# A change to a kernel

A Trainium2 kernel in raw Bass. Each change is traced through the code before it is run; then its result is given, and at the end why.

## The inputs

From the reference program:

~~~python
kernel_name = 'mk_seq_postln_d1_jaxref_r8_bf8921'
_drawn_inputs = setup_inputs
def setup_inputs(seed: int=0):
    np.random.seed(seed)
    _w = jnp.asarray
    def _L0_attn_setup():
        import jax, jax.numpy as jnp
        import numpy as np
        DIM = 128
        HEADS = 16
        DIM_HEAD = 64
        key = jax.random.key(seed)
        ks = jax.random.split(key, 6)
        inner = HEADS * DIM_HEAD
        s = lambda fan_in: 1.0 / np.sqrt(fan_in)
        return {'x': jax.random.normal(ks[0], (4, 512, DIM), dtype=jnp.float32), 'W_qkv': jax.random.normal(ks[1], (DIM, inner * 3), dtype=jnp.float32) * s(DIM), 'W_f': jax.random.normal(ks[2], (DIM_HEAD, DIM_HEAD), dtype=jnp.float32) * s(DIM_HEAD), 'b_f': jax.random.normal(ks[3], (DIM_HEAD,), dtype=jnp.float32) * 0.01, 'W_out': jax.random.normal(ks[4], (inner, DIM), dtype=jnp.float32) * s(inner), 'b_out': jax.random.normal(ks[5], (DIM,), dtype=jnp.float32) * 0.01}
    _L0_attn_in = _L0_attn_setup()
    def _L0_ffn_setup():
        import jax, jax.numpy as jnp
        import numpy as np
        NUM_EXPERTS = 8
        TOP_K = 2
        key = jax.random.key(seed)
        ks = jax.random.split(key, 6)
        B, S, D, F = (2, 256, 128, 512)
        E = NUM_EXPERTS
        sd = 1.0 / np.sqrt(D)
        sf = 1.0 / np.sqrt(F)
        return {'x': jax.random.normal(ks[0], (B, S, D), dtype=jnp.float32), 'gate_w': jax.random.normal(ks[1], (E, D), dtype=jnp.float32) * sd, 'w1': jax.random.uniform(ks[2], (F, E, D), dtype=jnp.float32, minval=-sd, maxval=sd), 'b1': jax.random.uniform(ks[3], (E, F), dtype=jnp.float32, minval=-sd, maxval=sd), 'w2': jax.random.uniform(ks[4], (D, E, F), dtype=jnp.float32, minval=-sf, maxval=sf), 'b2': jax.random.uniform(ks[5], (E, D), dtype=jnp.float32, minval=-sf, maxval=sf)}
    _L0_ffn_in = _L0_ffn_setup()
    _d = {'L0_attn_x': _L0_attn_in['x'], 'L0_attn_W_qkv': _L0_attn_in['W_qkv'], 'L0_attn_W_f': _L0_attn_in['W_f'], 'L0_attn_b_f': _L0_attn_in['b_f'], 'L0_attn_W_out': _L0_attn_in['W_out'], 'L0_attn_b_out': _L0_attn_in['b_out'], 'L0_ffn_gate_w': _L0_ffn_in['gate_w'], 'L0_ffn_w1': _L0_ffn_in['w1'], 'L0_ffn_b1': _L0_ffn_in['b1'], 'L0_ffn_w2': _L0_ffn_in['w2'], 'L0_ffn_b2': _L0_ffn_in['b2']}
    _x0 = _d['L0_attn_x']
    _d['L0_attn_x'] = jax.random.normal(jax.random.fold_in(jax.random.key(seed), 1), (8, 512, 128), dtype=_x0.dtype)
    del _x0
    return _d
def setup_inputs(seed=0):
    import zlib
    import numpy as np
    out = dict(_drawn_inputs(seed))
    spreads = {}
    factors = {'L0_attn_b_f': 8.0, 'L0_attn_b_out': 4.464, 'L0_ffn_b1': 7.025, 'L0_ffn_b2': 4.959}
    for name, (base, spread) in spreads.items():
        noise = np.random.default_rng([zlib.crc32(name.encode()), seed]).standard_normal(out[name].shape)
        drawn = base * np.exp(spread * noise) if base else spread * noise
        out[name] = jnp.asarray(drawn.astype(out[name].dtype))
    for name, factor in factors.items():
        out[name] = (out[name] * factor).astype(out[name].dtype)
    return out
~~~

## The kernel

This version passes the check below. Parts that the changes do not touch are left out, as marked.

~~~python
from contextlib import ExitStack
import numpy as np
import concourse.bass as bass
from concourse import mybir
ALU = mybir.AluOpType
ACT = mybir.ActivationFunctionType
AX_X = mybir.AxisListType.X
F32 = mybir.dt.float32
F32R = mybir.dt.float32r
BF16 = mybir.dt.bfloat16
I32 = mybir.dt.int32
U32 = mybir.dt.uint32
ds = bass.ds
P = 128
D = 128
B, S = 8, 512
N = B * S
TILES = S // P
# ... lines 19 to 21 left out
E, F = 8, 512
FC = F // P
TOPK = 2
PIECES = TILES * TOPK
BLK = 256
NBLK = (N * TOPK + E * (BLK - 1)) // BLK
REGION = N + BLK
SAFE = 6
EARLY = -(-(SAFE * S * TOPK - E * (BLK - 1)) // BLK)
LATE = NBLK - EARLY
ERAS = (4, SAFE, B - 1, B)
def whole(batches):
    return (batches * S * TOPK + E * (BLK - 1)) // BLK
NEEDS = [max(EARLY + E, whole(4)) if g < 4 else whole(6) if g < 6 else whole(g + 1) for g in range(B)]
# ... lines 36 to 41 stand in the diff
XS_ROWS = E * REGION + BLK
NOWHERE = E * REGION
# ... lines 44 to 49 left out
W_ROW = F + FC + FC * D + D
_C = {}
_at = 0
for _name, _n in (("ident", P), ("tri", P), ("ones", P), ("mask", CH * 32), ("iota", E), ("dest", B * TILES * TOPK),
                  ("first", E), ("block", NBLK), ("step", 16), ("turn", len(ERAS) * E), ("take", 2), ("spread", HD)):
# ... lines 55 to 58 left out
def shape_constants():
    c = np.zeros((P, C_COLS), np.float32)
    def put(name, value):
        lo, hi = _C[name]
        value = np.asarray(value, np.float32).reshape(-1, hi - lo)
        c[:len(value) if len(value) > 1 else P, lo:hi] = value
# ... lines 65 to 74 left out
    turn = np.where(np.arange(len(ERAS) * E) % E == E - 1, 1 - E, 1)
# ... lines 76 to 82 left out
def program(nc, x, xT, wqkvT, wf, bf, wout, bout, gwT, w12, consts, out):
    ctx = ExitStack()
    with ctx:
        def sb(name, shape, dt=F32):
            return ctx.enter_context(nc.sbuf_tensor(name, shape, dt))
        def pb(name, shape, dt=F32):
            return ctx.enter_context(nc.psum_tensor(name, shape, dt))
        def sem(name):
            return ctx.enter_context(nc.semaphore(name))
        xs = nc.dram_tensor("expert_rows", [XS_ROWS, ROW], F32, kind="Internal").ap()
        ys = nc.dram_tensor("expert_results", [TOPK * N, D], F32, kind="Internal").ap()
        cst = sb("cst", [P, _C["spread"][0]])
        def con(name, rows=P):
            lo, hi = _C[name]
            return cst[0:rows, lo:hi]
        x_raw = sb("x_raw", [P, B * TILES, D])
        xT_raw = sb("xT_raw", [P, N])
        x1 = sb("x1", [P, B * TILES, D])
        wq_hi, wq_lo = sb("wq_hi", [P, HD], F32R), sb("wq_lo", [P, HD], F32R)
        wk_hi, wk_lo = sb("wk_hi", [P, HD], F32R), sb("wk_lo", [P, HD], F32R)
        vo = sb("vo", [P, H * D])
        xT_hi, xT_lo = sb("xT_hi", [P, S], F32R), sb("xT_lo", [P, S], F32R)
        x_hi, x_lo = sb("x_hi", [P, TILES, D], F32R), sb("x_lo", [P, TILES, D], F32R)
        k_hi, k_lo = sb("k_hi", [P, TILES, HD], F32R), sb("k_lo", [P, TILES, HD], F32R)
        q_act = sb("q_act", [P, CH, S])
        gm = sb("gm", [P, HD])
        mixed = sb("mixed", [P, CH, D])
# ... lines 110 to 116 stand in the diff
        bf_col = sb("bf_col", [P, 1])
        bout_col = sb("bout_col", [P, 1])
# ... lines 119 to 123 left out
        rn = sb("rn", [P, 2, S])
# ... lines 125 to 134 left out
        tope = sb("tope", [P, TILES, 8])
        den = sb("den", [P, 2, TILES])
        topf = sb("topf", [P, TILES, TOPK])
        hot = sb("hot", [P, TILES, TOPK, E])
        hot_sum = sb("hot_sum", [P, TILES + 1, E], BF16)
# ... lines 140 to 146 stand in the diff
        upto = sb("upto", [1, 5, E])
        run = [sb(f"run{i}", [1, 16 + len(ERAS) * E]) for i in range(2)]
# ... lines 149 to 153 left out
        jump = sb("jump", [1, len(ERAS) * E])
        endi = sb("endi", [1, E], I32)
        tab = sb("tab", [1, 3, NBLK])
        tabi = sb("tabi", [1, 2, NBLK], I32)
        wqkvT_sb = q_act[:, :, :].rearrange("p c s -> p (c s)")[:, 0:3 * HD].rearrange("p (c d) -> p c d", d=D)
        q_space = q_act[:, :, :].rearrange("p c s -> p (c s)")
        spread_raw = q_space[:, 3 * HD:4 * HD].rearrange("p (c d) -> p c d", d=P)
        woutd = x1[:, 0:2 * CH, :].rearrange("p (c a) d -> p c a d", a=2)
# ... lines 162 to 170 stand in the diff
        xrow = [space[:, 2 * u * ROW:2 * (u + 1) * ROW].rearrange("p (c d) -> p c d", d=ROW)
                for space, fit in ((kT_space, 7), (rn_space, ROW_SLOTS - 7)) for u in range(fit)]
        w_raw = [xT_raw[:, u * W_ROW:(u + 1) * W_ROW] for u in range(3)] + [
            x_raw[:, :, :].rearrange("p c d -> p (c d)")[:, u * W_ROW:(u + 1) * W_ROW] for u in range(SLOTS - 3)]
        w2_raw = [w[:, F + FC:W_ROW - D].rearrange("p (c n) -> p c n", c=FC) for w in w_raw]
        b2_bc = [w[:, None, W_ROW - D:].broadcast_to([P, 2, D]) for w in w_raw]
        x1_space = x1[:, :, :].rearrange("p c d -> p (c d)")
        pair = [space[:, i * TILES * TOPK * D:(i + 1) * TILES * TOPK * D].rearrange("p (t k d) -> p t k d", k=TOPK, d=D)
                for space, i in ((x1_space, 0), (x1_space, 1), (x1_space, 2), (x1_space, 3), (qn_space, 0), (qn_space, 1), (x1_space, 0), (x1_space, 1))]
# ... lines 180 to 185 left out
        psO_z = psO[:, :].rearrange("p (t d) -> p t d", d=D)
# ... lines 187 to 189 left out
        psY2 = [bank[:, 0:2 * D].rearrange("p (t d) -> p t d", d=D) for bank in (psG[:, 1, :], psS)]
# ... lines 191 to 194 left out
        in_c, in_fold, in_x0, in_x, in_small = (sem(n) for n in ("in_c", "in_fold", "in_x0", "in_x", "in_small"))
        cleared, zero_ready, filled = (sem(n) for n in ("cleared", "zero_ready", "filled"))
        cast, fold_pe, fold_hi, fold_lo, mean_pe, gwc_ready = (
            sem(n) for n in ("cast", "fold_pe", "fold_hi", "fold_lo", "mean_pe", "gwc_ready"))
        xT_h, xT_l, x_h, x_l = (sem(n) for n in ("xT_h", "xT_l", "x_h", "x_l"))
        kT_pe, kT_done, kr_pe, k_h, k_l, q_pe, q_done, g_pe, g_done, m_pe, m_first, m_second = (
            sem(n) for n in ("kT_pe", "kT_done", "kr_pe", "k_h", "k_l", "q_pe", "q_done", "g_pe", "g_done", "m_pe", "m_first", "m_second"))
        ksum_done, ks_done, n_pe, n_step, qn_done, o_pe, zT_done = (
            sem(n) for n in ("ksum_done", "ks_done", "n_pe", "n_step", "qn_done", "o_pe", "zT_done"))
        z_pe, l_pe, c_pe, st_step, ln_step, x1_done, route, exp_done, scattered, table = (
            sem(n) for n in ("z_pe", "l_pe", "c_pe", "st_step", "ln_step", "x1_done", "route", "exp_done", "scattered", "table"))
        e_x, e_w, e_out = ([sem(f"{n}{u}") for u in range(ROW_SLOTS)] for n in ("e_x", "e_w", "e_out"))
        e_T, e_Th, e_up, e_gelu, e_down, e_y0, e_y1, e_y = (
            sem(n) for n in ("e_T", "e_Th", "e_up", "e_gelu", "e_down", "e_y0", "e_y1", "e_y"))
        in_xr0, in_fold_q, in_fold_v, tab_step = (sem(n) for n in ("in_xr0", "in_fold_q", "in_fold_v", "tab_step"))
        r_h, r_l, bc_pe, in_spread, spread_ready = (sem(n) for n in ("r_h", "r_l", "bc_pe", "in_spread", "spread_ready"))
        warmed, ends, padded, filled_rows = sem("warmed"), sem("ends"), sem("padded"), sem("filled_rows")
        scattered_last, cleared_row = [sem(f"scattered{o}") for o in (B - 2, B - 1)], sem("cleared_row")
        f_in, f_out = ([sem(f"{n}{g}") for g in range(B)] for n in ("f_in", "f_out"))
        f_sum, f_stats, f_ln, f_norm, f_norm_dve = (sem(n) for n in ("f_sum", "f_stats", "f_ln", "f_norm", "f_norm_dve"))
        f_last = [sem(f"f_last{h}") for h in range(2)]
        N_STEPS, LN_STEPS, ST_STEPS, ROUTE_STEPS = 3, 12, 2 * TILES, 22
        TOP_AT, HOT_AT = 10, 13
        class Steps:
            def __init__(self, eng, which, done):
                self.eng, self.which, self.n = eng, which, done
            def __call__(self, ins):
                ins.then_inc(self.which, 1)
                self.n = self.n + 1
            def wait(self):
                self.eng.wait_ge(self.which, self.n)
        def wait_alone(eng, which, value):
            eng.wait_ge(which, value)
# ... lines 228 to 231 left out
        def _(sp):
            wqkv_v = wqkvT.rearrange("(c p) d -> p c d", p=P)
            sp.dma_start(wqkvT_sb[:, CH:2 * CH, :], wqkv_v[:, CH:2 * CH, :]).then_inc(in_fold, 16)
            sp.wait_ge(cleared, 1)
            for r in (0, DH):
                sp.dma_start(wfd[r:r + DH, r:r + DH], wf).then_inc(in_fold, 16)
            sp.dma_start(xT_raw[:, 0:S], xT[:, 0:S]).then_inc(in_x0, 16)
            sp.dma_start(wqkvT_sb[:, 0:CH, :], wqkv_v[:, 0:CH, :]).then_inc(in_fold_q, 16)
            x_v = x.rearrange("(t p) d -> p t d", p=P)
            sp.dma_start(wqkvT_sb[:, 2 * CH:, :], wqkv_v[:, 2 * CH:, :]).then_inc(in_fold_v, 16)
            sp.wait_ge(cleared, 2)
            wout_v = wout.rearrange("(c a p) n -> a p c n", a=2, p=DH)
            for a in range(2):
                sp.dma_start(woutd[DH * a:DH * a + DH, :, a, :], wout_v[a]).then_inc(in_fold_v, 16)
            sp.dma_start(x_raw[:, 0:TILES, :], x_v[:, 0:TILES, :]).then_inc(in_xr0, 16)
            sp.dma_start(spread_raw[:, :, :], consts[:, _C["spread"][0]:C_COLS].rearrange("p (c d) -> p c d", d=P)).then_inc(in_spread, 16)
            sp.dma_start(xT_raw[:, S:N], xT[:, S:]).then_inc(in_x, 16)
            sp.dma_start(x_raw[:, TILES:, :], x_v[:, TILES:, :]).then_inc(in_x, 16)
            sp.wait_ge(zero_ready, 2)
            sp.dma_start(xs[NOWHERE:NOWHERE + BLK, :].rearrange("(p f) c -> p f c", p=P), zeros[:, :, :]).then_inc(filled, 16)
            def load_weights(n):
                expert = sp.value_load(tabi[0:1, 0, n:n + 1], min_val=0, max_val=E - 1)
                sp.dma_start(w_raw[n % SLOTS], w12[ds(expert, 1), :, :].rearrange("a p n -> (a p) n")).then_inc(e_w[n % SLOTS], 16)
            def load_rows(n):
                first = sp.value_load(tabi[0:1, 1, n:n + 1], min_val=0, max_val=NOWHERE)
                sp.dma_start(xrow[n % ROW_SLOTS], xs[ds(first, BLK), :].rearrange("(c p) d -> p c d", p=P)).then_inc(e_x[n % ROW_SLOTS], 16)
            sp.wait_ge(table, 2)
            sp.wait_ge(scattered, 16 * TILES * TOPK * SAFE)
            for n in range(SLOTS):
                load_rows(n)
                load_weights(n)
            y_v = ys.rearrange("(p t k) d -> p t k d", p=P, k=TOPK)
            def fetch(g):
                wait_stored(NEEDS[g])
                if g >= 6:
                    sp.wait_ge(f_out[g - 6], 16)
                sp.dma_start(pair[g], y_v[:, g * TILES:(g + 1) * TILES, :, :]).then_inc(f_in[g], 16)
            def clear_end(ex):
                end = sp.value_load(endi[0:1, ex:ex + 1], min_val=ex * REGION, max_val=(ex + 1) * REGION - BLK)
                sp.dma_start(xs[ds(end, BLK), :].rearrange("(p f) c -> p (f c)", p=P),
                             zeros[:, :, :].rearrange("p f c -> p (f c)")).then_inc(padded, 16)
            def wait_stored(blocks_):
                for u in range(min(ROW_SLOTS, blocks_)):
                    sp.wait_ge(e_out[u], 32 * ((blocks_ - 1 - u) // ROW_SLOTS + 1))
            for n in range(SLOTS, NBLK):
                if 11 <= n < 15:
                    if n == 11:
                        sp.wait_ge(ends, 1)
                    for ex in (2 * (n - 11), 2 * (n - 11) + 1):
                        clear_end(ex)
                if n == EARLY:
                    sp.wait_ge(table, 4)
                    sp.wait_ge(filled, 16)
                    sp.wait_ge(padded, 16 * E)
                    for which in scattered_last:
                        sp.wait_ge(which, 16 * TILES * TOPK)
                if n >= ROW_SLOTS:
                    sp.wait_ge(e_out[n % ROW_SLOTS], 32 * (n // ROW_SLOTS))
                load_rows(n)
                sp.wait_ge(e_y, n - SLOTS + 1)
# ... lines 292 to 296 left out
            sp.wait_ge(f_out[1], 16)
            for h in range(2):
                at = slice((B - 1) * TILES + 2 * h, (B - 1) * TILES + 2 * h + 2)
                sp.dma_start(pair[B - 1][:, 2 * h:2 * h + 2, :, :], y_v[:, at, :, :]).then_inc(f_last[h], 16)
            sp.wait_ge(f_norm_dve, 2)
            sp.dma_start(out_v[:, B * TILES - 2:, :], pair[B - 1][:, 2:, 1, :]).then_inc(f_out[B - 1], 16)
            for g in range(B):
                sp.wait_ge(f_out[g], 16 if g < B - 1 else 32)
        @block.gpsimd
        def _(pool):
            pool.memset(wfd[:, :], 0.0).then_inc(cleared, 1)
            pool.memset(x1[:, 0:2 * CH, :], 0.0).then_inc(cleared, 1)
            def low(out_, full_, hi_):
                return pool.tensor_tensor(out_, full_, hi_.bitcast(F32), ALU.subtract)
            def scatter(o, pieces):
                if pieces[0] == 0:
                    pool.wait_ge(filled_rows, o + 1)
# ... lines 314 to 333 stand in the diff
            def store(n):
                pool.wait_ge(e_y, n + 1)
                u, r = n % SLOTS, n % ROW_SLOTS
# ... lines 337 to 345 stand in the diff
            mm = pe.matmul
            def three(outp, a_hi, a_lo, b_hi, b_lo, start=True, stop=True):
# ... lines 348 to 356 left out
            mm(psS[:, 0:E], con("ones"), gw[:, :], start=True, stop=True).then_inc(mean_pe, 1)
            pe.wait_ge(in_fold_q, 16)
            for c in range(CH):
                last = mm(psG[:, c // 4, c % 4 * P:(c % 4 + 1) * P], wqkvT_sb[:, c, :], wfd[:, :], start=True, stop=True)
# ... lines 361 to 367 stand in the diff
                        pe.wait_ge(fold_lo, 3)
                    last = mm((psO, psS, psG[:, 0, :], psG[:, 1, :])[cc // 2][:, cc % 2 * 256:(cc % 2 + 1) * 256],
# ... lines 370 to 372 left out
            def logits(p):
                pe.wait_ge(zT_done, p + 1)
                pe.wait_ge(route, ROUTE_STEPS * p)
                for j in range(TILES):
                    last = mm(psS_l[:, j, :], zT[:, j * P:(j + 1) * P], gwc[:, :], start=True, stop=True)
                last.then_inc(l_pe, 1)
                for j in range(TILES):
                    last = pe.transpose(psO_z[:, j, :], zT[:, j * P:(j + 1) * P], con("ident"))
                last.then_inc(z_pe, 1)
            def ranks(o):
                pe.wait_ge(route, ROUTE_STEPS * o + HOT_AT)
                mm(psS_c[:, :, :], tri_b[:, :], hot_sum[:, :, :], start=True, stop=False)
                for j in range(TILES):
                    last = mm(psS_c[:, j + 1:, :], ones_b[:, :], hot_sum[:, j:j + 1, :].broadcast_to([P, TILES - j, E]),
                              start=False, stop=j == TILES - 1)
                last.then_inc(c_pe, 1)
            def attention(b):
                cur, prev, old = b < B, 1 <= b <= B, b >= 2
# ... lines 391 to 423 left out
                def output(c):
                    if c == 0:
                        pe.wait_ge(m_first, b)
                        pe.wait_ge(x1_done, TILES * p)
# ... lines 428 to 449 left out
                def gram(h, tiles):
# ... lines 451 to 462 left out
                    if tiles[-1] == TILES - 1:
                        last.then_inc(g_pe, 1)
                def mix(half):
# ... lines 466 to 472 left out
                    last.then_inc(m_pe, 1)
# ... lines 474 to 508 left out
            def turn_rows(n):
# ... lines 510 to 514 left out
                for c in range(2):
                    last = pe.transpose(psX2[bank_of(n)][:, c * P:(c + 1) * P], xrow[n % ROW_SLOTS][:, c, 0:D], con("ident"))
                last.then_inc(e_T, 1)
# ... lines 518 to 536 left out
            for n in range(NBLK + 2):
# ... lines 538 to 540 left out
                    logits(B - 1)
                if 1 <= n <= NBLK:
# ... lines 543 to 549 stand in the diff
            def hi(out_, in_, func=ACT.Copy, **kw):
                return act.activation(out_, in_, func, **kw)
# ... lines 552 to 559 left out
            hi(xT_hi[:, :], xT_raw[:, 0:S]).then_inc(xT_h, 1)
            for i, (to, src) in enumerate(((wk_hi[:, 0:512], psA[:, 1, 0:512]), (wk_hi[:, 512:], psA[:, 1, 512:]),
                                           (wq_hi[:, :], psG[:, :, :].rearrange("p a s -> p (a s)")))):
                act.wait_ge(fold_pe, (1, 1, 2)[i])
                hi(to, src).then_inc(fold_hi, 1)
            def exponents(o):
# ... lines 566 to 577 stand in the diff
                    act.activation(x1[:, p * TILES + j, :], psO_z[:, j, :], ACT.Identity,
                                   bias=ln[:, 3, j:j + 1], scale=ln[:, 1, j:j + 1]).then_inc(x1_done, 1)
            def attention(b):
                cur, prev, old = b < B, 1 <= b <= B, b >= 2
                p, o = b - 1, b - 2
                def key(c):
# ... lines 584 to 588 left out
                    hi(kT[:, n % KT_SLOTS, :], bankA[c % 2], ACT.Relu, bias=bf_col[:, 0:1]).then_inc(kT_done, 1)
                def key_hi(c):
                    act.wait_ge(kr_pe, CH * b + c + 1)
                    if c == 0:
                        act.wait_ge(g_pe, 2 * b)
                    hi(k_hi[:, :, c * P:(c + 1) * P], bankA[2 + c % 2].rearrange("p (t d) -> p t d", d=P)).then_inc(k_h, 1)
                def query(c):
# ... lines 596 to 601 left out
                    hi(q_act[:, c, :], bankA[c % 4], ACT.Relu, bias=bf_col[:, 0:1]).then_inc(q_done, 1)
                if cur:
# ... lines 604 to 606 left out
                    act.wait_ge(g_pe, 2 * b)
                    hi(x_hi[:, :, :], x_raw[:, b * TILES:(b + 1) * TILES, :]).then_inc(x_h, 1)
                for c in range(CH):
                    if cur and c + 1 < CH:
                        key(c + 1)
                    if cur:
                        key_hi(c)
                    if old and c == 3:
                        exponents(o)
                    if old and c == 6:
                        fill(o)
                if cur:
                    for c in range(CH):
                        query(c)
                    if b == 0:
                        act.wait_ge(fold_pe, 5)
                        hi(vo[:, 1024:], psG[:, :, :].rearrange("p a s -> p (a s)")).then_inc(fold_hi, 1)
                if cur:
                    if prev:
                        first_norm(p)
                    if b + 1 < B:
                        if b == 0:
# ... lines 629 to 643 stand in the diff
            for b in range(B + 1):
                attention(b)
            act.activation(warm[:, 1:2], zeros[:, 0, 0:1], ACT.Gelu_apprx_tanh).then_inc(warmed, 1)
            def last_norm(g):
                act.wait_ge(f_ln, LN_STEPS * (1 if g < 4 else 2 if g < 6 else g - 3))
                some = TILES if g < B - 1 else 2
                for t in range(some):
                    i = g * TILES + t
                    act.activation(pair[g][:, t, 1, :], pair[g][:, t, 0, :], ACT.Identity,
                                   bias=ln[:, 3, i:i + 1], scale=ln[:, 1, i:i + 1]).then_inc(f_norm, 1)
# ... lines 654 to 664 left out
            for n in range(NBLK + 1):
                if n < NBLK:
                    act.wait_ge(e_T, n + 1)
                    if n >= 2:
                        act.wait_ge(e_up, FC * (n - 1))
                    v = n % 2
# ... lines 671 to 680 stand in the diff
            for g in range(3, B):
                last_norm(g)
        @block.vector
        def _(dve):
            def lo(out_, full_, hi_):
                return dve.tensor_tensor(out_, full_, hi_.bitcast(F32), ALU.subtract)
            def norm_steps(step, cols):
# ... lines 688 to 690 left out
                step(dve.tensor_scalar(y.bitcast(I32), v.bitcast(I32), -0.5, RSQRT_SEED, ALU.mult, ALU.add))
# ... lines 692 to 698 left out
                step.wait()
                step(dve.scalar_tensor_tensor(nb, mv[:, cols, 0], -1.0, y, ALU.mult, ALU.mult))
# ... lines 701 to 707 stand in the diff
            dve.wait_ge(cleared_row, 6)
            dve.wait_ge(in_c, 16)
            dve.tensor_copy(ones_b[:, :], con("ones")).then_inc(cast, 1)
            dve.tensor_copy(tri_b[:, :], con("tri")).then_inc(cast, 1)
            dve.tensor_copy(base[:, :], con("first")).then_inc(cast, 1)
# ... lines 713 to 719 left out
            dve.scalar_tensor_tensor(gwc[:, :], psS[:, 0:E], -1.0 / D, gw[:, :], ALU.mult, ALU.add).then_inc(gwc_ready, 1)
            first_ = con("first", 1)
# ... lines 722 to 724 left out
            def count(lo_, n):
                tb.wait()
                tb(dve.tensor_tensor(full[:, 0:n * E, :], hist[:, lo_:lo_ + n, :].rearrange("p r e -> p (r e)")[:, :, None].broadcast_to([1, n * E, 16]),
                                     con("step", 1)[:, None, :].broadcast_to([1, n * E, 16]), ALU.is_gt))
# ... lines 729 to 731 left out
            def running(pair, n, shifts):
                for i, by in enumerate(shifts):
                    old, new = pair[i % 2], pair[(i + 1) % 2]
                    tb(dve.tensor_tensor(new[:, 16:16 + n], old[:, 16:16 + n], old[:, 16 - by:16 - by + n], ALU.add))
                    tb.wait()
                return pair[len(shifts) % 2]
            def place_blocks(cum, n):
                eras = n // E
                tb(dve.scalar_tensor_tensor(at_row[:, 0:n].rearrange("p (a e) -> p a e", e=E), at_row[:, 0:n].rearrange("p (a e) -> p a e", e=E),
                                            float(BLK), first_[:, None, :].broadcast_to([1, eras, E]), ALU.mult, ALU.add))
                tb.wait()
# ... lines 743 to 754 stand in the diff
                tb(dve.tensor_reduce(tab[:, to, 0:n], scaled, AX_X, ALU.add))
                tb.wait()
            def write_table(lo_, n):
                tb(dve.scalar_tensor_tensor(tab[:, 2, 0:n], con("block", 1)[:, 0:n], float(BLK), tab[:, 1, 0:n], ALU.mult, ALU.add))
                tb.wait()
                dve.tensor_copy(tabi[:, 0, lo_:lo_ + n], tab[:, 0, 0:n]).then_inc(table, 1)
                dve.tensor_scalar(tabi[:, 1, lo_:lo_ + n], tab[:, 2, 0:n], at_row[:, 0:1], float(NOWHERE), ALU.add, ALU.min).then_inc(table, 1)
            def early_table(part):
                A, cum = run_e[0], run_e[0]
                if part == 0:
                    tb.wait()
                    tb(dve.tensor_scalar(hist[:, 0, :], hist[:, 2, :], -float(BLK - 1), None, ALU.add))
                    count(0, 3)
                    tb(dve.tensor_tensor(A[:, 16:16 + E], upto[:, 0, :], upto[:, 1, :], ALU.min))
                    tb.wait()
                    tb(dve.tensor_tensor(A[:, 16 + E:16 + 2 * E], upto[:, 0, :], A[:, 16:16 + E], ALU.subtract))
                if part == 1:
                    tb.wait()
                    running(run_e, 2 * E, (1, 2, 4, 8))
# ... lines 774 to 785 stand in the diff
                if part == 0:
                    count(3, 2)
                    tb(dve.tensor_scalar(taken[:, 1:], cum_e[:, 16:16 + 2 * E], float(EARLY), None, ALU.min))
                    tb(dve.tensor_tensor(run[0][:, 16 + E:16 + n], upto[:, 2:5, :].rearrange("p r e -> p (r e)"),
                                         upto[:, 1:4, :].rearrange("p r e -> p (r e)"), ALU.subtract))
                    tb(dve.tensor_copy(run[0][:, 16:16 + E], upto[:, 1, :]))
                    tb.wait()
                    tb(dve.tensor_tensor(share[:, :], taken[:, 1:], taken[:, 0:2 * E], ALU.subtract))
                    tb.wait()
                    tb(dve.tensor_tensor(run[0][:, 16:16 + 2 * E], run[0][:, 16:16 + 2 * E], share[:, :], ALU.subtract))
                if part == 1:
                    tb.wait()
                    cum = running(run, n, (1, 2, 4, 8, 16))
                    tb(dve.tensor_tensor(at_row[:, 0:E], share[:, 0:E], cum[:, 15:15 + E], ALU.subtract))
                    tb(dve.tensor_tensor(at_row[:, E:n], upto[:, 1:4, :].rearrange("p r e -> p (r e)"), cum[:, 15 + E:15 + n], ALU.subtract))
                    tb.wait()
                    tb(dve.tensor_tensor(at_row[:, E:2 * E], at_row[:, E:2 * E], share[:, E:], ALU.add))
# ... lines 803 to 813 stand in the diff
                    self.o, self.step = o, Steps(dve, route, ROUTE_STEPS * o + 1)
                def pick(self):
                    step = self.step
                    wait_alone(dve, step.which, step.n)
                    for j in range(TILES):
                        step(dve.max(top[:, j, :], logit[:, j, :]))
                    wait_alone(dve, step.which, step.n)
                    for j in range(TILES):
                        step(dve.max_index(topi[:, j, :], top[:, j, :], logit[:, j, :]))
                    step(dve.tensor_tensor(topd[:, :, :], top[:, :, :], top[:, :, 0:1].broadcast_to([P, TILES, 8]), ALU.subtract))
                def mark(self):
                    step = self.step
                    step.wait()
                    step(dve.tensor_copy(topf[:, :, :], topi[:, :, 0:TOPK]))
                    step.wait()
                    step(dve.tensor_tensor(hot[:, :, :, :].rearrange("p t k e -> p (t k) e"),
                                           con("iota")[:, None, :].broadcast_to([P, TILES * TOPK, E]),
                                           topf[:, :, :].rearrange("p t k -> p (t k)")[:, :, None].broadcast_to([P, TILES * TOPK, E]),
                                           ALU.is_equal))
                    step.wait()
                    step(dve.tensor_tensor(hot_sum[:, 0:TILES, :], hot[:, :, 0, :], hot[:, :, 1, :], ALU.add))
                def weigh(self):
                    step, o = self.step, self.o
                    dve.wait_ge(exp_done, o + 1)
                    step(dve.tensor_reduce(den[:, 0, :], tope[:, :, :], AX_X, ALU.add))
# ... lines 839 to 851 stand in the diff
                    dve.wait_ge(c_pe, o + 1)
                    step(dve.tensor_tensor(rank[:, :, :], psS_c[:, 0:TILES, :], base[:, None, :].broadcast_to([P, TILES, E]), ALU.add))
                    step.wait()
                    step(dve.tensor_tensor(base[:, :], base[:, :], psS_c[:, TILES, :], ALU.add))
                    step(dve.tensor_tensor(picked[:, :, :, :], hot[:, :, :, :],
                                           rank[:, :, None, :].broadcast_to([P, TILES, TOPK, E]), ALU.mult))
# ... lines 858 to 864 stand in the diff
                dve.wait_ge(z_pe, p + 1)
                st = Steps(dve, st_step, ST_STEPS * p)
                for j in range(TILES):
                    st(dve.bn_stats(stats[:, j, :], psO_z[:, j, :]))
                wait_alone(dve, st.which, st.n)
# ... lines 870 to 872 left out
            def scale_logits(p):
                norm_steps(Steps(dve, ln_step, LN_STEPS * p), slice(0, TILES))
                dve.wait_ge(ln_step, LN_STEPS * (p + 1))
                dve.wait_ge(l_pe, p + 1)
                dve.tensor_tensor(logit[:, :, :], psS_l, ln[:, 1, 0:TILES][:, :, None].broadcast_to([P, TILES, E]),
                                  ALU.mult).then_inc(route, 1)
            def attention(b):
                cur, prev, old = b < B, 1 <= b <= B, b >= 2
# ... lines 881 to 897 left out
                def mixed_second():
                    dve.wait_ge(m_pe, 2 * b + 2)
                    dve.wait_ge(o_pe, CH * b)
                    dve.tensor_copy(mixed[:, CH // 2:, :], bankA[3].rearrange("p (c d) -> p c d", d=D)).then_inc(m_second, 1)
                for c in range(CH):
                    if prev:
                        normalise(c)
                    if cur and c:
# ... lines 906 to 918 stand in the diff
                if b == 0:
                    dve.wait_ge(in_spread, 16)
# ... lines 921 to 929 left out
                if old:
                    router.place()
                if cur:
                    dve.wait_ge(ksum_done, CH // 2 * (b + 1))
# ... lines 934 to 942 stand in the diff
                    ns(dve.tensor_scalar(rn[:, 0, :], psG[:, 1, :], NORM_EPS, None, ALU.add))
                    ns.wait()
                    for h in range(2):
                        half = slice(h * S // 2, (h + 1) * S // 2)
                        ns(dve.reciprocal(rn[:, 1, half], rn[:, 0, half]))
# ... lines 948 to 953 stand in the diff
            def result(n):
                u, r = n % SLOTS, n % ROW_SLOTS
# ... lines 956 to 960 left out
                for c in range(2):
                    dve.scalar_tensor_tensor(yrow[u][:, c, :], yrow[u][:, c, :], xrow[r][:, c, D + 1:D + 2], xrow[r][:, c, 0:D],
                                             ALU.mult, ALU.add).then_inc((e_y1, e_y)[c], 1)
            def last_means(g, tiles, arrived):
# ... lines 965 to 971 left out
                wait_alone(dve, st.which, st.n)
# ... lines 973 to 977 left out
            last_router = Router(B - 1)
            for n in range(NBLK + 2):
                if n >= 2:
# ... lines 981 to 1000 stand in the diff
                    last_chain(*CHAIN_AT[n])
# ... lines 1002 to 1009 left out
def kernel(L0_attn_x, L0_attn_W_qkv, L0_attn_W_f, L0_attn_b_f, L0_attn_W_out, L0_attn_b_out,
# ... lines 1011 to 1015 left out
    x = np.asarray(L0_attn_x).reshape(N, D)
    w1 = np.transpose(np.asarray(L0_ffn_w1), (1, 2, 0))
    b1 = np.transpose(np.asarray(L0_ffn_b1).reshape(E, FC, P), (0, 2, 1))
    w2 = np.transpose(np.asarray(L0_ffn_w2).reshape(D, E, FC, P), (1, 3, 2, 0)).reshape(E, P, FC * D)
    b2 = np.broadcast_to(np.asarray(L0_ffn_b2)[:, None, :], (E, P, D))
    arrays = {
        "x": f(x), "xT": f(x.T), "wqkvT": f(np.asarray(L0_attn_W_qkv).T), "wf": f(L0_attn_W_f), "bf": f(L0_attn_b_f),
        "wout": f(L0_attn_W_out), "bout": f(L0_attn_b_out), "gwT": f(np.asarray(L0_ffn_gate_w).T),
        "w12": f(np.concatenate([w1, b1, w2, b2], axis=2)),
# ... lines 1025 to 1032 left out
~~~

## The check

Each version is built for the chip and then run in the instruction-level simulator with its race detector on. The run must end, and the outputs must be finite and agree with the reference within bounds. A version can fail by a data race, a semaphore race, a deadlock, NaN or inf, wrong values, a read of memory that it has not written, or a refusal by the build. The simulator fills memory that was never written with NaN and refuses most reads of bytes that still belong to an earlier tile.

## Change 1, to the kernel above

~~~diff
--- before.py
+++ after.py
@@ -36,6 +36,7 @@
 FETCH = {31: 0, 32: 1, 33: 2, 34: 3, 37: 4, 38: 5}
 STAT_AT = {31: 0, 32: 1, 33: 2, 35: 3, 37: 4, 38: 5, 40: 6}
 CHAIN_AT = {36: (0, 4), 39: (4, 6), 40: (6, 7)}
+PIECE_AT = {3: 0, 4: 1, 6: 2, 7: 3, 9: 4, 10: 5, 12: 6, 13: 7}
 NORM_AT = {37: 0, 38: 1, 39: 2}
 PAIRED = 8
 ROW = D + 4
@@ -110,7 +111,7 @@
         kT = sb("kT", [P, KT_SLOTS, S])
         ksum = sb("ksum", [P, CH])
         qn = sb("qn", [P, 4, S])
-        rows = sb("rows", [P, TILES, TOPK, ROW])
+        rows_2 = [sb(f"rows{i}", [P, TILES, TOPK, ROW]) for i in range(2)]
         zeros = sb("zeros", [P, BLK // P, ROW])
         warm = sb("warm", [P, 2])
         wfd = sb("wfd", [P, P])
@@ -140,7 +141,7 @@
         rank = sb("rank", [P, TILES, E])
         picked = sb("picked", [P, TILES, TOPK, E])
         posf = sb("posf", [P, TILES, TOPK])
-        pos = sb("pos", [P, TILES, TOPK], I32)
+        pos_2 = [sb(f"pos{i}", [P, TILES, TOPK], I32) for i in range(2)]
         base = sb("base", [P, E])
         hist = sb("hist", [1, 5, E])
         full = sb("full", [1, 3 * E, 16])
@@ -162,9 +163,8 @@
         zT = qn[:, 3, :]
         kT_space = kT[:, :, :].rearrange("p c s -> p (c s)")
         rn_space = rn[:, :, :].rearrange("p a s -> p (a s)")
-        past_e = [rn[0:1, a, :] for a in range(2)]
         qn_space = qn[:, :, :].rearrange("p a s -> p (a s)")
-        past_l = [qn_space[0:1, a * 704:(a + 1) * 704] for a in range(2)]
+        past = [qn_space[0:1, a * 704:(a + 1) * 704] for a in range(2)]
         rows_T = r_rest[:, :]
         hT = [q_space[:, v * FC * BLK:(v + 1) * FC * BLK].rearrange("p (c s) -> p c s", c=FC) for v in range(2)]
         yrow = [q_space[:, 2 * FC * BLK + 2 * u * D:2 * FC * BLK + 2 * (u + 1) * D].rearrange("p (c d) -> p c d", d=D) for u in range(SLOTS)]
@@ -314,20 +314,21 @@
                     pool.wait_ge(route, ROUTE_STEPS * (o + 1))
                 for i in pieces:
                     j, k = i // TOPK, i % TOPK
-                    pool.indirect_dma_start(xs, bass.IndirectOffsetOnAxis(ap=pos[:, j, k:k + 1], axis=0),
-                                            rows[:, j, k, :], None).then_inc(scattered if o < SAFE else scattered_last[o - SAFE], 16)
+                    pool.indirect_dma_start(xs, bass.IndirectOffsetOnAxis(ap=pos_2[o % 2][:, j, k:k + 1], axis=0),
+                                            rows_2[o % 2][:, j, k, :], None).then_inc(scattered if o < SAFE else scattered_last[o - SAFE], 16)
             pool.wait_ge(xT_h, 1)
             low(xT_lo[:, :], xT_raw[:, 0:S], xT_hi[:, :]).then_inc(xT_l, 1)
             for b in range(B + 1):
                 if b < B:
                     pool.wait_ge(x_h, b + 1)
                     low(x_lo[:, :, :], x_raw[:, b * TILES:(b + 1) * TILES, :], x_hi[:, :, :]).then_inc(x_l, 1)
-                if b == B:
-                    pool.wait_ge(m_pe, 2 * B)
-                if b >= 3:
+                if 3 <= b < B:
                     scatter(b - 3, range(TILES, PIECES))
                 if b >= 2:
-                    scatter(b - 2, range(TILES if b < B else PIECES))
+                    scatter(b - 2, range(TILES))
+                if b == B - 1:
+                    pool.wait_ge(g_pe, 2 * b + 1)
+                    scatter(b - 2, range(TILES, PIECES))
                 if b + 1 < B:
                     pool.wait_ge(xT_h, b + 2)
                     low(xT_lo[:, :], xT_raw[:, (b + 1) * S:(b + 2) * S], xT_hi[:, :]).then_inc(xT_l, 1)
@@ -337,9 +338,12 @@
                 for c in range(2):
                     pool.indirect_dma_start(ys, bass.IndirectOffsetOnAxis(ap=xrow[r][:, c, D:D + 1].bitcast(I32), axis=0),
                                             yrow[u][:, c, :], None, bounds_check=TOPK * N - 1, oob_is_err=False).then_inc(e_out[r], 16)
+            for n in range(2):
+                pool.wait_ge(e_T, n + 1)
+                scatter(B - 2, (TILES + 2 * n, TILES + 2 * n + 1))
             for n in range(NBLK):
-                if 5 <= n < 5 + PIECES:
-                    scatter(B - 1, (n - 5,))
+                if n in PIECE_AT:
+                    scatter(B - 1, (PIECE_AT[n],))
                 store(n)
         @block.tensor
         def _(pe):
@@ -361,7 +365,7 @@
             last.then_inc(fold_pe, 1)
             def fold_values():
                 pe.wait_ge(in_fold_v, 48)
-                pe.wait_ge(cast, 5)
+                pe.wait_ge(cast, 6)
                 pe.wait_ge(gwc_ready, 1)
                 for cc in range(CH):
                     if cc == 4:
@@ -543,7 +547,7 @@
                     first_layer(n - 1)
                 if n >= 2:
                     second_layer(n - 2)
-                if n == 6:
+                if n == 4:
                     ranks(B - 1)
         @block.scalar
         def _(act):
@@ -566,12 +570,10 @@
                 act.wait_ge(route, ROUTE_STEPS * o + TOP_AT)
                 act.activation(tope[:, :, :], topd[:, :, :], ACT.Exp).then_inc(exp_done, 1)
             def fill(o):
-                if o == B - 1:
-                    act.wait_ge(scattered_last[0], 16 * TILES * TOPK)
-                else:
-                    act.wait_ge(scattered, 16 * TILES * TOPK * o)
+                if o >= 2:
+                    act.wait_ge(scattered, 16 * TILES * TOPK * (o - 1))
                 act.wait_ge(x1_done, TILES * (o + 1))
-                hi(rows[:, :, :, 0:D], x1[:, o * TILES:(o + 1) * TILES, None, :].broadcast_to([P, TILES, TOPK, D]), scale=0.5).then_inc(filled_rows, 1)
+                hi(rows_2[o % 2][:, :, :, 0:D], x1[:, o * TILES:(o + 1) * TILES, None, :].broadcast_to([P, TILES, TOPK, D]), scale=0.5).then_inc(filled_rows, 1)
             def first_norm(p):
                 act.wait_ge(ln_step, LN_STEPS * (p + 1))
                 for j in range(TILES):
@@ -629,15 +631,17 @@
                             act.wait_ge(in_x, 32)
                         act.wait_ge(q_pe, CH * (b + 1))
                         hi(xT_hi[:, :], xT_raw[:, (b + 1) * S:(b + 2) * S]).then_inc(xT_h, 1)
-                    for h in range(2):
+                    def gram_copy(h):
                         act.wait_ge(g_pe, 2 * b + h + 1)
                         if h == 0:
                             act.wait_ge(m_pe, 2 * b)
                         hi(gm[:, h * 512:(h + 1) * 512], psG[:, h, :]).then_inc(g_done, 1)
+                    gram_copy(0)
                     act.wait_ge(n_step, N_STEPS * (b + 1))
                     act.wait_ge(r_l, b)
                     hi(r_hi[:, :], rn[:, 1, :]).then_inc(r_h, 1)
                     hi(r_rest[:, :], rn[:, 1, :], scale=con("take")[:, 1:2]).then_inc(r_h, 1)
+                    gram_copy(1)
                     act.wait_ge(m_pe, 2 * b + 1)
                     act.wait_ge(o_pe, CH * b)
                     hi(mixed[:, 0:CH // 2, :], bankA[2].rearrange("p (c d) -> p c d", d=D)).then_inc(m_first, 1)
@@ -671,10 +675,11 @@
                     hi(rows_T[:, v * BLK:(v + 1) * BLK], psX2[bank_of(n)], scale=2.0).then_inc(e_Th, 1)
                 if n >= 1:
                     gelu(n - 1)
+                if n == 1:
+                    first_norm(B - 1)
+                if n == 2:
+                    exponents(B - 1)
                 if n == 3:
-                    first_norm(B - 1)
-                if n == 4:
-                    exponents(B - 1)
                     fill(B - 1)
                 if n in NORM_AT:
                     last_norm(NORM_AT[n])
@@ -701,7 +706,8 @@
             dve.memset(zeros[:, :, :], 0.0).then_inc(zero_ready, 1)
             dve.wait_ge(zero_ready, 1)
             dve.memset(zeros[:, :, D:D + 1].bitcast(I32), 65535).then_inc(zero_ready, 1)
-            dve.memset(rows[:, :, :, :], 0.0).then_inc(cast, 1)
+            for rows_ in rows_2:
+                dve.memset(rows_[:, :, :, :], 0.0).then_inc(cast, 1)
             dve.memset(hot_sum[:, :, :], 0.0).then_inc(cast, 1)
             for t_ in (*run, *run_e, taken, jump):
                 dve.memset(t_[:, :], 0.0).then_inc(cleared_row, 1)
@@ -743,12 +749,12 @@
                 tb(dve.tensor_tensor(jump[:, 0:n - 1], at_row[:, 1:n], at_row[:, 0:n - 1], ALU.subtract))
                 if eras > 2:
                     tb(dve.tensor_scalar(jump[:, n - 1:n], at_row[:, n - 1:n], -1.0, float(NOWHERE), ALU.mult, ALU.add))
-            def gone(past, cum, n, k):
+            def gone(cum, n, k):
                 table_ = past[0][:, 0:n * k].rearrange("p (n k) -> p n k", k=k)
                 tb(dve.tensor_tensor(table_, cum[:, None, 16:16 + k].broadcast_to([1, n, k]),
                                      con("block", 1)[:, 0:n, None].broadcast_to([1, n, k]), ALU.is_le))
                 tb.wait()
-            def summed(past, to, by, n, k):
+            def summed(to, by, n, k):
                 table_, scaled = (past[i][:, 0:n * k].rearrange("p (n k) -> p n k", k=k) for i in range(2))
                 tb(dve.tensor_tensor(scaled, table_, by[:, None, 0:k].broadcast_to([1, n, k]), ALU.mult))
                 tb.wait()
@@ -774,12 +780,12 @@
                 if part == 2:
                     tb(dve.tensor_scalar(at_row[:, 0:E], cum[:, 15:15 + E], -1.0, None, ALU.mult))
                     tb(dve.tensor_tensor(at_row[:, E:2 * E], upto[:, 1, :], cum[:, 15 + E:15 + 2 * E], ALU.subtract))
-                    gone(past_e, cum, EARLY, 2 * E)
+                    gone(cum, EARLY, 2 * E)
                     place_blocks(cum, 2 * E)
                 if part == 3:
-                    summed(past_e, 0, con("turn", 1), EARLY, 2 * E)
+                    summed(0, con("turn", 1), EARLY, 2 * E)
                 if part == 4:
-                    summed(past_e, 1, jump, EARLY, 2 * E)
+                    summed(1, jump, EARLY, 2 * E)
                     write_table(0, EARLY)
             def late_table(part):
                 n, cum_e = len(ERAS) * E, run_e[0]
@@ -803,11 +809,11 @@
                     tb.wait()
                     place_blocks(cum, n)
                 if part == 2:
-                    gone(past_l, run[1], LATE, n)
+                    gone(run[1], LATE, n)
                 if part == 3:
-                    summed(past_l, 0, con("turn", 1), LATE, n)
+                    summed(0, con("turn", 1), LATE, n)
                 if part == 4:
-                    summed(past_l, 1, jump, LATE, n)
+                    summed(1, jump, LATE, n)
                     write_table(EARLY, LATE)
             class Router:
                 def __init__(self, o):
@@ -839,13 +845,11 @@
                     step.wait()
                     step(dve.reciprocal(den[:, 1, :], den[:, 0, :]))
                     step.wait()
-                    if o == B - 1:
-                        dve.wait_ge(scattered_last[0], 16 * TILES * TOPK)
-                    else:
-                        dve.wait_ge(scattered, 16 * TILES * TOPK * o)
-                    step(dve.tensor_tensor(rows[:, :, :, D + 1], tope[:, :, 0:TOPK],
+                    if o >= 2:
+                        dve.wait_ge(scattered, 16 * TILES * TOPK * (o - 1))
+                    step(dve.tensor_tensor(rows_2[o % 2][:, :, :, D + 1], tope[:, :, 0:TOPK],
                                            den[:, 1, :][:, :, None].broadcast_to([P, TILES, TOPK]), ALU.mult))
-                    step(dve.tensor_copy(rows[:, :, :, D].bitcast(I32),
+                    step(dve.tensor_copy(rows_2[o % 2][:, :, :, D].bitcast(I32),
                                          con("dest")[:, o * TILES * TOPK:(o + 1) * TILES * TOPK].rearrange("p (t k) -> p t k", k=TOPK)))
                 def place(self):
                     step, o = self.step, self.o
@@ -858,7 +862,7 @@
                     step.wait()
                     step(dve.tensor_reduce(posf[:, :, :], picked[:, :, :, :], AX_X, ALU.add))
                     step.wait()
-                    step(dve.tensor_copy(pos[:, :, :], posf[:, :, :]))
+                    step(dve.tensor_copy(pos_2[o % 2][:, :, :], posf[:, :, :]))
                     if o + 1 in ERAS:
                         remember(1 + ERAS.index(o + 1))
             def means(p):
@@ -906,13 +910,11 @@
                         key_lo(c - 1)
                     if cur and c % 2:
                         column_sums(c // 2)
-                    if b == B and c < 5:
-                        early_table(c)
-                    if old and c == (1 if cur else 5):
+                    if old and c == 1:
                         router.pick()
-                    if old and c == (2 if cur else 6):
+                    if old and c == 2:
                         router.mark()
-                    if old and c == (5 if cur else 7):
+                    if old and c == 5:
                         router.weigh()
                 if cur:
                     key_lo(CH - 1)
@@ -934,9 +936,14 @@
                     dve.wait_ge(n_pe, b)
                     dve.tensor_tensor(ksd[:, :, :], con("mask").rearrange("p (c h) -> p c h", h=QUAD),
                                       ksum[:, :, None].broadcast_to([P, CH, QUAD]), ALU.mult).then_inc(ks_done, 1)
+                if b == B - 1:
+                    early_table(0)
+                    early_table(1)
                 if cur and prev:
                     means(p)
                     scale_logits(p)
+                if b == B - 1:
+                    early_table(2)
                 if cur:
                     dve.wait_ge(n_pe, b + 1)
                     ns = Steps(dve, n_step, N_STEPS * b)
@@ -948,6 +955,9 @@
                     dve.wait_ge(r_h, 2 * b + 2)
                     dve.scalar_tensor_tensor(r_hl[:, :], r_hi[:, :].bitcast(F32), con("take")[:, 0:1], r_rest[:, :],
                                              ALU.mult, ALU.add).then_inc(r_l, 1)
+                    if b == B - 1:
+                        early_table(3)
+                        early_table(4)
                     mixed_second()
             for b in range(B + 1):
                 attention(b)
@@ -981,20 +991,18 @@
                     result(n - 2)
                 if n == 0:
                     means(B - 1)
+                    scale_logits(B - 1)
                 if n == 1:
-                    scale_logits(B - 1)
-                if n == 2:
                     last_router.pick()
+                    last_router.mark()
                 if n == 3:
-                    last_router.mark()
-                if n == 5:
                     last_router.weigh()
-                if n == 6:
+                if n == 4:
                     last_router.place()
                     last_router.step.wait()
                     dve.tensor_copy(endi[:, :], base[0:1, :]).then_inc(ends, 1)
-                if 7 <= n < 12:
-                    late_table(n - 7)
+                if 5 <= n < 10:
+                    late_table(n - 5)
                 if n in STAT_AT:
                     last_means(STAT_AT[n], range(TILES), f_in[STAT_AT[n]])
                 if n in CHAIN_AT:
~~~

### Trace

1. Hunks in order.
- `PIECE_AT`: block numbers at which batch 7's scatter pieces are issued.
- `rows` and `pos` become pairs indexed by `o % 2`.
- `past_e` in `rn` goes; `past` in `qn_space` serves both tables.
- Pool: the scatter schedule changes, with new waits on `g_pe` and `e_T`.
- PE: `cast` count 5 to 6; `ranks(B - 1)` from n=6 to n=4.
- ACT: `fill` waits for `scattered` two batches back; `gram_copy(1)` moves behind the `r_hi` and `r_rest` writes; `first_norm`, `exponents` move earlier.
- DVE: two memsets; `gone` and `summed` lose an argument; `weigh` has the wait of `fill`; `early_table` moves to b=7; last router and late table move earlier.

2. Counts and space. `cast` gets two row memsets, `hot_sum`, `ones_b`, `tri_b` and `base`: 6, matching `pe.wait_ge(cast, 6)`. `rows_2` adds 4·2·132·4 = 4224 bytes per partition and `pos_2` a small tile. The printed large buffers come to roughly 170 KiB; some allocations are left out, so no full total can be formed.

3. Scatter coverage. Pool at b=2 issues o=0 pieces 0..3; at b=3 o=0 pieces 4..7, then o=1 pieces 0..3. At b=7 it issues o=4 pieces 4..7, o=5 pieces 0..3, waits `g_pe` 15, then o=5 pieces 4..7. At b=8 it issues o=6 pieces 0..3, and the two `e_T` steps issue (4,5) and (6,7). `PIECE_AT` has eight entries for o=7. Every piece is issued once, so SP's `16 * TILES * TOPK * SAFE` = 768 is reached without any o=6 increment.

4. Does `past` in `qn` overwrite live data at b=7? EARLY is ceil(4104/256) = 17, so `gone` writes 17·16 = 272 columns from 0 and `summed` 272 from 704, in slots 0 and 1. `zT` is slot 3, columns 1536 up. `early_table(2)` follows `scale_logits(p)`, which waits `l_pe`; `logits(p)` itself waits `zT_done`, behind the outputs that read `qn`, and the Trainium skill's tensor page says matmuls complete in program order. `summed` ends with `tb.wait()` before the next batch's `normalise`. Late: 22·32 = 704 per half, ending at 1408. These ranges are safe.

5. Is the early table's input there? At b=7, `router.place()` for o=5 runs first; o+1 = 6 is in ERAS at index 1, so `remember(2)` fills the row that `early_table(0)` reads. That order closes it, apart from `remember`'s own left-out body.

6. Does the moved tail deadlock? DVE n=0 gives `scale_logits`, n=1 `pick` and `mark`; ACT n=2 exponents wait route +10, which is 1+4+4+1. DVE weighs at n=3 and places at n=4, when PE runs `ranks`, whose wait was met by `mark` at n=1. Pool at n=3 waits for `filled_rows` 8 and route 176 before store(3); ACT n=3 and DVE n=4 supply them. DVE n=4 runs only `result(2)` first, needing PE's second layer 2 and no later store. No printed cycle appears.

7. ACT's second gram copy now follows a wait on `n_step`. `psG[:, 1, :]` carries both that gram half and the normaliser sums. Whether the PE's normaliser matmul waits for `g_done` of half 1 is in left-out lines. If it did, this would hang; nothing printed shows it.

8. Do the new `scattered` waits name the right DMAs? The removed form was `act.wait_ge(scattered, 16 * TILES * TOPK * o)`. Scatter of o cannot start before `filled_rows` o+1, so that value was the total of every increment that could exist then. The new form is `act.wait_ge(scattered, 16 * TILES * TOPK * (o - 1))`, to free `rows_2[o % 2]` from batch o-2.

9. Run o=2, at b=4. ACT waits 128, meant as the eight DMAs of o=0. Pool at b=3 has issued o=0 pieces 4..7 and, as soon as `filled_rows` 2 and route 44 are met, o=1 pieces 0..3; at b=4 o=1 pieces 4..7 are issued ahead of scatter 2. All use `.then_inc(scattered if o < SAFE else ...)`. Sixteen DMAs can therefore contribute up to 256 toward the value 128.

10. Is scatter 1 ordered behind completion of scatter 0 by anything? `fill(1)` has no scattered wait, since `if o >= 2`; `weigh` for o=1 has none either. Scatter 1 waits only for `filled_rows` and `route`. Pool's issue order is not completion order: the Trainium skill's DMA page says completion is not ordered across the 16 engines, and that two in-flight DMAs sharing a semaphore can let a threshold pass on the later DMA's early increments.

11. A middle and the last trip: o=4 waits 384 while o=3's DMAs may be in flight beside o=2's. o=6 waits 640, but `g_pe` permits all of o=5 to be issued at b=7, so 768 can be pending. `scatter(5)` required `fill(5)`, whose wait 512 targets o=3, so o=4 is not shown finished. For o=7 the wait is 768, the full total on that semaphore, and exact. Thus o=2..6 are ambiguous in both `fill` and `weigh`.

12. Consequence: a read of `rows_2[0]` by a slow piece of o=0 may still be pending when ACT or DVE overwrites it for o=2, and likewise `pos_2`. This data race follows from the ambiguous wait; the wait itself is the root. The kernel elsewhere uses per-slot `e_x`, `e_out`, `scattered_last` and `f_last`, but that does not alter the count here.

13. Weighing: the certain structural fault is the `scattered` threshold, reachable first at o=2 on ACT or DVE, which different DMAs' increments can meet. The data race on `rows_2` is its shadow. The hidden gram order is a lesser hang risk. The forecast is a semaphore race report, with a pass left possible only if same-queue scatters are treated as completing in order.

Verdict before the run: it fails with a semaphore race (chance of passing: 17 in 100).

### Result

The version failed with a semaphore race.

~~~text
SemaphoreRace: DVE (I-6477) waits for semaphore $145 scattered >= 128, which can be met by Pool (I-1463) (incremented it to 16), Pool (I-1466) (incremented it to 32), Pool (I-1469) (incremented it to 48), Pool (I-1472) (incremented it to 64), Pool (I-1479) (incremented it to 80), Pool (I-1482) (incremented it to 96), Pool (I-1485) (incremented it to 112), Pool (I-1488) (incremented it to 128) and also by Pool (I-1493) (incremented it to 144), Pool (I-1496) (incremented it to 160), Pool (I-1499) (incremented it to 176), Pool (I-1502) (incremented it to 192), Pool (I-1509) (incremented it to 208), Pool (I-1512) (incremented it to 224), Pool (I-1515) (incremented it to 240), Pool (I-1518) (incremented it to 256): on hardware the wait may pass after either.
~~~

## Trying a fix

Steps 8 to 11 found this fault. DVE's `weigh` for o=2 waits `scattered` >= 128, meant for batch 0's eight Pool DMAs ending at I-1488, but batch 1's eight, I-1493 to I-1518, can also meet it. Each parity of `rows_2` needs its own count.

~~~diff
--- before.py
+++ after.py
@@ -211,4 +211,5 @@
         warmed, ends, padded, filled_rows = sem("warmed"), sem("ends"), sem("padded"), sem("filled_rows")
         scattered_last, cleared_row = [sem(f"scattered{o}") for o in (B - 2, B - 1)], sem("cleared_row")
+        scattered_2 = [scattered, sem("scattered_odd")]
         f_in, f_out = ([sem(f"{n}{g}") for g in range(B)] for n in ("f_in", "f_out"))
         f_sum, f_stats, f_ln, f_norm, f_norm_dve = (sem(n) for n in ("f_sum", "f_stats", "f_ln", "f_norm", "f_norm_dve"))
@@ -257,5 +258,6 @@
                 sp.dma_start(xrow[n % ROW_SLOTS], xs[ds(first, BLK), :].rearrange("(c p) d -> p c d", p=P)).then_inc(e_x[n % ROW_SLOTS], 16)
             sp.wait_ge(table, 2)
-            sp.wait_ge(scattered, 16 * TILES * TOPK * SAFE)
+            for which in scattered_2:
+                sp.wait_ge(which, 16 * TILES * TOPK * (SAFE // 2))
             for n in range(SLOTS):
                 load_rows(n)
@@ -316,5 +318,5 @@
                     j, k = i // TOPK, i % TOPK
                     pool.indirect_dma_start(xs, bass.IndirectOffsetOnAxis(ap=pos_2[o % 2][:, j, k:k + 1], axis=0),
-                                            rows_2[o % 2][:, j, k, :], None).then_inc(scattered if o < SAFE else scattered_last[o - SAFE], 16)
+                                            rows_2[o % 2][:, j, k, :], None).then_inc(scattered_2[o % 2] if o < SAFE else scattered_last[o - SAFE], 16)
             pool.wait_ge(xT_h, 1)
             low(xT_lo[:, :], xT_raw[:, 0:S], xT_hi[:, :]).then_inc(xT_l, 1)
@@ -572,5 +574,5 @@
             def fill(o):
                 if o >= 2:
-                    act.wait_ge(scattered, 16 * TILES * TOPK * (o - 1))
+                    act.wait_ge(scattered_2[o % 2], 16 * TILES * TOPK * (o // 2))
                 act.wait_ge(x1_done, TILES * (o + 1))
                 hi(rows_2[o % 2][:, :, :, 0:D], x1[:, o * TILES:(o + 1) * TILES, None, :].broadcast_to([P, TILES, TOPK, D]), scale=0.5).then_inc(filled_rows, 1)
@@ -847,5 +849,5 @@
                     step.wait()
                     if o >= 2:
-                        dve.wait_ge(scattered, 16 * TILES * TOPK * (o - 1))
+                        dve.wait_ge(scattered_2[o % 2], 16 * TILES * TOPK * (o // 2))
                     step(dve.tensor_tensor(rows_2[o % 2][:, :, :, D + 1], tope[:, :, 0:TOPK],
                                            den[:, 1, :][:, :, None].broadcast_to([P, TILES, TOPK]), ALU.mult))
~~~

Each parity receives 128 per batch, so batches 2 to 7 wait for 128, 128, 256, 256, 384 and 384, exactly the increments then possible. The next scatter of that parity follows both `fill` and `weigh`. SP takes 384 from each, still 768 together. One semaphore is added. The risks are a left-out use of `scattered` and a fault hidden by this one, such as the moved gram copy or SP's earlier loads; a pass is somewhat likelier than not. Chance of passing: 68 in 100.

The patched version passed the check.

The pass confirms that one count per parity of `rows_2` closes the race, and shows that neither the moved gram copy nor SP's earlier loads is a fault for the check; the patched version was not run on a chip. The patch cures the fault and gives up no overlap, only one more semaphore. `scattered_last` already has one semaphore per batch, so no other printed place needs mending.

## Why change 1 failed

The rule is that a wait for a count of in-flight DMAs' increments is safe only if an increment it does not count is ordered after the wait, or after the increments it does count. The scatters of o=1 had neither order against the wait meant for o=0. The Trainium skill's DMA page gives the chip's side: in-flight DMAs sharing a semaphore can satisfy a threshold through the later one's early increments.

Before change 1, `fill(o)` waited for every scatter issued so far, and scatter o could not start before that fill.

A chip could be harmed, since `rows_2[0]` could be overwritten while an o=0 piece still reads it (not run).

The trace in hindsight. The forecast of a semaphore race was right. Steps 9 and 10 decided it and hold: 128 wanted, 256 available, and no wait between the scatters of o=0 and o=1. The result refutes the reservation of step 13 about same-queue scatters completing in order. The patched version keeps the gram order of step 7 and passes, so that hang does not occur in the simulator. Steps 5 and 7 rested partly on left-out lines. The overwrite of step 12 was not reported.

To carry over. When a buffer is doubled and a DMA-completion wait is relaxed from all batches to all but the latest, list every increment that can be issued before the wait: if some that the threshold does not count are not ordered behind the counted ones, order them so, hold them until after the wait, or give each buffer half its own semaphore.
